# A change to a kernel

A Trainium2 kernel in raw Bass. Each change is traced through the code before it is run; then its result is given, and at the end why.

## The inputs

From the reference program:

~~~python
kernel_name = 'mk_metaformer_d2_conv_nhwc768_r2_f59fe3'
~~~

The reference program's inputs, by name, type and shape:

~~~text
x: float32 [1, 32, 32, 384]
L0_conv_qkv_w: float32 [1152, 384]
L0_conv_qkv_b: float32 [1152]
L0_conv_proj_w: float32 [384, 384]
L0_conv_proj_b: float32 [384]
L0_ffn_gate_w: float32 [8, 384]
L0_ffn_gate_b: float32 [8]
L0_ffn_w_fc: float32 [8, 1536, 384]
L0_ffn_b_fc: float32 [8, 1536]
L0_ffn_w_proj: float32 [8, 384, 1536]
L0_ffn_b_proj: float32 [8, 384]
L1_conv_wq: float32 [384, 384]
L1_conv_bq: float32 [384]
L1_conv_wk: float32 [384, 384]
L1_conv_bk: float32 [384]
L1_conv_wv: float32 [384, 384]
L1_conv_bv: float32 [384]
L1_conv_wo: float32 [384, 384]
L1_conv_bo: float32 [384]
L1_conv_attn_biases: float32 [12, 2]
L1_conv_ln1_g: float32 [384]
L1_conv_ln1_b: float32 [384]
L1_conv_ln3_g: float32 [384]
L1_conv_ln3_b: float32 [384]
L1_conv_w1: float32 [384, 1536]
L1_conv_b1: float32 [1536]
L1_conv_w2: float32 [1536, 384]
L1_conv_b2: float32 [384]
L1_ffn_gate_w: float32 [384, 6]
L1_ffn_gate_b: float32 [6]
L1_ffn_w1: float32 [6, 384, 1536]
L1_ffn_b1: float32 [6, 1536]
L1_ffn_w2: float32 [6, 1536, 384]
L1_ffn_b2: float32 [6, 384]
~~~

## The kernel

This version passes the check below. Parts that the changes do not touch are left out, as marked.

~~~python
from contextlib import ExitStack
from itertools import groupby
import numpy as np
import concourse.bass as bass
from concourse import mybir
F32 = mybir.dt.float32
F32R = mybir.dt.float32r
BF16 = mybir.dt.bfloat16
U32 = mybir.dt.uint32
I32 = mybir.dt.int32
ALU = mybir.AluOpType
ACT = mybir.ActivationFunctionType
AX = mybir.AxisListType
P = 128
T = 1024
C = 384
# ... lines 17 to 19 left out
NT = T // P
NC_ = C // P
NF = F // P
H = 12
D = C // H
HPC = P // D
SCALE = float(D) ** -0.5
HALF = 512
NH = T // HALF
# ... lines 29 to 38 left out
TILES = EM + TOP * T // NARROW
# ... lines 40 to 43 left out
HALVES = 2
SPLIT = (4, 6)
QT = T // NARROW
H_RING = 3
HELD = 4 * C
STEPS = 9
QUARTER = 256
NQ = T // QUARTER
HEADS = (0, 4, 8, 1, 2, 3, 5, 6, 7, 9, 10, 11)
DONE_AT = (5, 8, 11)
POOL_HEADS = 2
ROW_DMAS = 4 * (HPC - 1) - (POOL_HEADS - 1)
GROUP = 4
NG = NF // GROUP
ROW_MAX = 96
XN_RING = 4
P_RING = 6
PAIR_RING = 2
PART = T // HPC
# ... lines 63 to 69 stand in the diff
W1_AT = 28
W1_PIECES = 9
W1_OVER = 6
LOW_ROW = 32
HIGH_AT = 78
TURN_BANK = (6, 7, 3, 4, 5, 6, 7, 6)
TURN_AFTER = {5: 1, 6: 2, 7: 6}
NEG = 1
T_BANK = {1: (4, 5, 4, 5, 2, 3, 2, 3), 4: (4, 5, 4, 5, 3, 4, 5, 3), 5: (4, 5, 4, 5, 4, 5, 2, 7)}
SCORES = ((6, 7), (2, 3))
X_BANK = 4
TOTAL = NT * EM
def build(nc, a, out):
    with ExitStack() as ctx:
        program(nc, a, out, ctx)
# ... lines 85 to 99 stand in the diff
    return M_RING + 2 * (u % 2)
def program(nc, a, out, ctx):
    def sb(name, shape, dt=F32, where=ctx):
        return where.enter_context(nc.sbuf_tensor(name, shape, dt))
    def sem(name):
        return ctx.enter_context(nc.semaphore(name))
    grouped = [nc.dram_tensor(f"grouped{n}", (SLOTS, W), F32, kind="Internal").ap() for n in range(2)]
    unread = [nc.dram_tensor(f"unread{n}", (P, P), F32, kind="Internal").ap() for n in range(2)]
    residual = [nc.dram_tensor("residual0", (T + P, C), F32, kind="Internal").ap(), out]
    LN_PE = {0: 0, 1: NT, 3: 2 * NT, 4: 3 * NT, 5: 4 * NT}
    BY_HALVES = (0, 1, 4, 5)
    ROOTS = {k: sum(2 if j in BY_HALVES else 1 for j in range(k)) for k in range(6)}
    XN = {0: 0, 1: NT, 3: 2 * NT, 4: 3 * NT, 5: 4 * NT}
    x_res = sb("x_res", [P, NT, C])
    rows = sb("rows", [P, NT, W])
    flat = rows[:, :, 0:C]
    row_token = rows[:, :, C]
    row_lane = rows[:, :, C + 1]
    row_second = rows[:, :, C + 2]
# ... lines 119 to 130 left out
        at = f % (HELD // n_own) * n_own
# ... lines 132 to 146 left out
    ones = sb("ones", [P, P])
# ... lines 148 to 155 left out
    with ExitStack() as att:
        q_stack = sb("q_stack", [P, H, T], F32R, att)
        k_stack = sb("k_stack", [P, H, T], F32R, att)
        v_tok = sb("v_tok", [P, NT, C], F32, att)
        b_o = sb("b_o", [P, C], F32, att)
        ones_v = sb("ones_v", [P, D], F32, att)
        neg_max = sb("neg_max", [P, H, NT], F32, att)
        row_max = sb("row_max", [P, H, NT, NH], F32, att)
        variate = sb("variate", [P, 12, H], F32, att)
        key_of = sb("key_of", [P, P], BF16, att)
        bias_of = sb("bias_of", [P, H, P], BF16, att)
        trig = sb("trig", [P, 2, NT, ROPE], F32, att)
        shift = sb("shift", [NT, 2, P], F32R, att)
        with ExitStack() as early:
            w_qkv = sb("w_qkv", [P, NC_, 3 * C], F32, early)
            b_qkv = sb("b_qkv", [P, 3 * C], F32, early)
            stage = sb("stage", [P, 2, 4, NC_, QUARTER], F32R, early)
            qk_tok = sb("qk_tok", [P, 2 * C], F32, early)
            rot = sb("rot", [P, 4, H, ROPE], F32, early)
# ... lines 175 to 238 left out
        at = NC_ * (t % (NT // 2))
# ... lines 240 to 252 left out
    def named(name):
        if name not in G:
            G[name] = sem(name)
        return G[name]
    EACH = {"qk_mm": NT, "qk": NT, "qk_tr": NT, "hi": NT, "lo": NT, "v_mm": NT, "v": NT,
            "act_rows": 2 * NT, "pool_rows": POOL_HEADS * NT,
            "mx_mm": H * (NH * NT + 1), "mx_read": H * NH * NT, "neg": H, "shift": H, "st": H * NT, "exp": H * NT,
            "pv": H * NT, "pair": PAIRS, "den_mm": PAIRS, "acc_copy": H,
            "rec": 2 * H, "norm": H, "proj": NT, "proj_add": NT, "bo": NT}
    def since(n, name, value):
        return named(name), n * EACH[name] + value
# ... lines 264 to 266 left out
    def _(sp):
# ... lines 268 to 270 left out
        def attention_weights(n, pre):
            load(f"{pre}w", w_qkv[:, :, :], a[f"{pre}qkv"].rearrange("(c p) n -> p c n", p=P))
            load(f"{pre}w", b_qkv[:, :], a[f"{pre}bqkv"].partition_broadcast(P))
            load(f"{pre}bias_o", b_o[:, :], a[f"{pre}bo"].partition_broadcast(P))
        def stacks(n, pre):
            sp.wait_ge(named("ones_c"), 1)
            sp.dma_start(k_stack[ROW_MAX:ROW_MAX + 1, :, :].rearrange("p h (t q) -> p (h t) q", t=NT).bitcast(F32),
                         ones[0:H * NT, :]).then_inc(named(f"{pre}ones_row"), 16)
            for qr in range(NQ):
                sp.wait_ge(*since(n, "lo", 2 * (qr + 1)))
                tok = slice(qr * QUARTER, (qr + 1) * QUARTER)
                for j in range(HPC):
                    done = named(f"{pre}stack{qr % 2}" if j else f"{pre}first{qr % 2}")
                    by_pool = j < POOL_HEADS
                    for stack, block_at, kind in ((q_stack, 1, 1), (q_stack, 2, 0), (k_stack, 2, 3),
                                                  (k_stack, 1, 2))[:3 if by_pool else 4]:
                        sp.dma_start(stack[D * block_at:D * block_at + D, j:H:HPC, tok].bitcast(F32),
                                     stage[D * j:D * j + D, qr % 2, kind, :, :].bitcast(F32)).then_inc(done, 16)
            for i in range(2):
                sp.wait_ge(named(f"{pre}first{i}"), 16 * 3 * NQ // 2)
                sp.wait_ge(named(f"{pre}stack{i}"), 16 * ROW_DMAS * NQ // 2)
            for by in ("act_rows", "pool_rows"):
                sp.wait_ge(*since(n, by, 2 * NT))
            load("w_o", w_o[:, :, :], a[f"{pre}wo"].rearrange("(c p) n -> p c n", p=P))
            for h in range(H + 2):
                if h < H:
                    sp.wait_ge(*since(n, "shift", h + 1))
                    sp.dma_start(q_stack[ROW_MAX:ROW_MAX + 1, HEADS[h], :].rearrange("p (t q) -> p t q", t=NT).bitcast(F32),
                                 shift[:, h % 2, :].bitcast(F32)).then_inc(named(f"{pre}shifted{h % 2}"), 16)
                if h >= 2:
                    done = h - 2
                    c, j = divmod(HEADS[done], HPC)
                    sp.wait_ge(*since(n, "norm", done + 1))
                    for part in range(HPC):
                        sp.dma_start(attT[D * j:D * j + D, c, part * PART:part * PART + PART],
                                     att_q[D * part:D * part + D, done % 2, :]).then_inc(named(f"moved{done % 2}"), 16)
# ... lines 307 to 319 left out
        def later_experts(n, pre, n_e):
# ... lines 321 to 323 left out
            for r in range(n_e):
# ... lines 325 to 329 left out
                first = sp.value_load(plan[0:1, 1, r:r + 1], min_val=0, max_val=TILES)
                with sp.Fori(0, n_tiles) as i:
                    g = first + i
# ... lines 333 to 337 left out
        def put_residual(n, pre):
            for half in range(NH):
                of_half = slice(half * NT // NH, (half + 1) * NT // NH)
                if n:
                    sp.wait_ge(named("ff_add"), (half + 1) * NT // NH)
                else:
                    sp.wait_ge(*since(n, "proj_add", (half + 1) * NT // NH))
# ... lines 345 to 356 left out
        for half in range(2):
            load(f"x_in{half}", x_res[:, 4 * half:4 * half + 4, :],
                 a["x"][half * HALF:half * HALF + HALF, :].rearrange("(t p) c -> p t c", p=P))
        attention_weights(0, "l0")
# ... lines 361 to 364 left out
        stacks(0, "l0")
        sp.wait_ge(*since(0, "pv", H * NT))
        sp.wait_ge(*since(0, "den_mm", PAIRS))
        weights(0, "l0", 0, None, a["l0w2"][0])
        put_residual(0, "l0")
        load("ffc", b1[:, :, :], a["b1"])
        sp.wait_ge(named("b2_zero"), 2)
        output_row(0, "l0", 0, a["l0b2"][0:1, :])
        first_rows(0, "l0")
        later_experts(0, "l0", E0)
# ... lines 375 to 379 left out
        attention_weights(1, "l1")
        load("l1trig", trig[:, :, :, :], a["trig"])
        load("l1bias", variate[:, 0:2, :], a["attn_biases"].partition_broadcast(P))
        stacks(1, "l1")
        sp.wait_ge(*since(1, "pv", H * NT))
        sp.wait_ge(*since(1, "den_mm", PAIRS))
        weights(1, "l1", 0, None, a["mlp_w2"])
# ... lines 387 to 389 left out
        output_row(0, "l1", 0, a["mlp_b2"])
        output_row(1, "l1", 1, a["l1b2"][0:1, :])
        weights(1, "l1", 1, a["l1w1"][0], a["l1w2"][0])
        put_residual(1, "l1")
        first_rows(1, "l1")
        later_experts(1, "l1", E1)
# ... lines 396 to 400 left out
    def variate_tables(pool):
# ... lines 402 to 411 left out
        step(pool.tensor_scalar(diff, diff, float(D) ** 0.5, 0.0, ALU.mult, ALU.add))
        pieces = bias_of[:, 0, 0:3 * H].rearrange("p (i h) -> p i h", i=3)
# ... lines 414 to 436 left out
        for h in range(H):
            pool.tensor_scalar(bias_of[:, h, :], key_of[:, :], own[:, h:h + 1], None,
                               ALU.mult).then_inc(named("bias_of"), 1)
# ... lines 440 to 481 left out
    def exchange(pool, n, pre, n_e):
# ... lines 483 to 486 left out
        for half in range(HALVES):
# ... lines 488 to 498 left out
        for r in range(n_e):
# ... lines 500 to 502 left out
            if r:
                first = pool.value_load(plan[0:1, 1, r:r + 1], min_val=0, max_val=TILES)
                first_block = pool.value_load(plan[0:1, 2, r:r + 1], min_val=0, max_val=TILES * NB)
            with pool.Fori(0, n_tiles) as i:
                g = first + i if r else i
# ... lines 508 to 539 left out
        first = pool.value_load(plan[0:1, 1, n_e - 1:n_e], min_val=0, max_val=TILES)
        first_block = pool.value_load(plan[0:1, 2, n_e - 1:n_e], min_val=0, max_val=TILES * NB)
        pool.wait_ge(loaded, (first + of_last) * 16 + 16)
# ... lines 543 to 559 left out
    def middle_rows(pool, n):
        for t in range(NT):
            pool.wait_ge(*since(n, "hi", t + 1))
            for j in range(POOL_HEADS):
                ins = pool.tensor_copy(k_stack[D:2 * D, j:H:HPC, t * P:(t + 1) * P],
                                       stage[D * j:D * j + D, t // 2 % 2, 2, :,
                                             P * (t % 2):P * (t % 2) + P].bitcast(F32))
                ins.then_inc(named("pool_rows"), 1)
        pool.wait_ge(*since(n, "pool_rows", POOL_HEADS * NT))
# ... lines 569 to 609 left out
    def _(pool):
# ... lines 611 to 614 left out
        pool.memset(ones[:, :], 1.0).then_inc(named("ones_c"), 1)
        pool.wait_ge(named("ident"), 1)
        pool.wait_ge(named("ones_c"), 1)
        for n, pre in enumerate(("l0", "l1")):
            if n:
                pool.wait_ge(named("all_out"), 1)
            pool.memset(ones_v[:, :], 1.0).then_inc(named("ones"), 1)
            if n:
                variate_tables(pool)
                pool.wait_ge(named("bias_of"), H)
            pool.wait_ge(named("ones"), n + 1)
# ... lines 626 to 657 left out
    def _(dve):
# ... lines 659 to 671 left out
        def ask_root(k, variance, eps, half=None):
            of = part(k, half)
            dve.tensor_scalar(var_eps[:, of], variance[:, of], eps, None, ALU.add).then_inc(named("var"), 1)
        def take_root(k, half=None):
# ... lines 676 to 682 left out
        def root(k, variance, eps, half=None):
# ... lines 684 to 695 left out
                if t >= XN_RING:
                    dve.wait_ge(named("ln_tr"), LN_PE[3] + t - XN_RING + 1)
                dve.tensor_scalar(xn[:, t % XN_RING, :], x_res[:, t, :], bn_mv[:, t, 0:1], newton[:, t:t + 1],
                                  ALU.subtract, ALU.mult).then_inc(named("xn"), 1)
            for t in range(NT):
                dve.tensor_scalar(flat[:, t, :], x_res[:, t, :], bn_mv[:, t, 0:1], rstd_both[:, t:t + 1],
                                  ALU.subtract, ALU.mult).then_inc(named("flat"), 1)
        def ask_normal(k, eps, half):
            dve.wait_ge(named("stats"), XN[k] + part(k, half).stop)
            ask_root(k, bn_mv[:, :, 1], eps, half)
        def normal(k, src, dst, t):
            if k == 1 and t == 0:
                dve.wait_ge(named("cleared"), CLEARED)
            if dst is None and t >= XN_RING:
                dve.wait_ge(named("ln_tr"), LN_PE[k] + t - XN_RING + 1)
            to = dst[:, t, :] if dst is not None else xn[:, t % XN_RING, :]
            dve.tensor_scalar(to, src[:, t, :], bn_mv[:, t, 0:1], rstd[:, t:t + 1],
                              ALU.subtract, ALU.mult).then_inc(named("xn"), 1)
        def take_normal(k, src, dst, half):
# ... lines 715 to 721 stand in the diff
            for t in range(NT + 1):
                if t < NT:
                    b = 3 * (t % 2)
                    dve.wait_ge(*since(n, "qk_mm", t + 1))
                    if t:
                        dve.wait_ge(*since(n, "qk_tr", t))
                    for i in range(2):
                        ins = dve.tensor_tensor(qk_tok[:, C * i:C * i + C], bank[:, b + i, 0:C],
                                                b_qkv[:, C * i:C * i + C], ALU.add)
                    if n:
# ... lines 732 to 737 stand in the diff
                    if u % 2 == 0 and u >= 4:
                        dve.wait_ge(named(f"{pre}first{u // 2 % 2}"), 16 * 3 * (u // 4))
                        dve.wait_ge(named(f"{pre}stack{u // 2 % 2}"), 16 * ROW_DMAS * (u // 4))
                    for i in range(2):
                        tok = slice(P * (u % 2), P * (u % 2) + P)
                        ins = dve.tensor_tensor(stage[:, u // 2 % 2, 2 * i + 1, :, tok],
                                                bank[:, 6 + i, 0:C].rearrange("p (c q) -> p c q", c=NC_),
                                                stage[:, u // 2 % 2, 2 * i, :, tok].bitcast(F32), ALU.subtract)
                    ins.then_inc(named("lo"), 1)
                if t < NT:
                    dve.wait_ge(*since(n, "v_mm", t + 1))
                    dve.tensor_tensor(v_tok[:, t, :], bank[:, b + 2, 0:C], b_qkv[:, 2 * C:3 * C],
                                      ALU.add).then_inc(named("v"), 1)
        def rope(t):
            cos = trig[:, 0, t, :].unsqueeze(1).to_broadcast([P, H, ROPE])
            sin = trig[:, 1, t, :].unsqueeze(1).to_broadcast([P, H, ROPE])
            for i in range(2):
                qk = qk_tok[:, C * i:C * i + C].rearrange("p (h d) -> p h d", h=H)
                x1, x2 = qk[:, :, 0:ROPE], qk[:, :, D // 2:D // 2 + ROPE]
                dve.tensor_tensor(rot[:, 0], x1, cos, ALU.mult)
                dve.tensor_tensor(rot[:, 1], x2, sin, ALU.mult)
                dve.tensor_tensor(rot[:, 2], x2, cos, ALU.mult)
                step(dve.tensor_tensor(rot[:, 3], x1, sin, ALU.mult))
                dve.tensor_tensor(x1, rot[:, 0], rot[:, 1], ALU.subtract)
                ins = dve.tensor_tensor(x2, rot[:, 2], rot[:, 3], ALU.add)
# ... lines 763 to 769 stand in the diff
                for _ in range(count):
                    if at[0] == len(order):
                        return
                    kind, h, t, half = order[at[0]]
                    dve.wait_ge(*since(n, "mx_mm", at[0] + 1))
                    if kind == "tile":
# ... lines 776 to 782 stand in the diff
                        if h >= 2:
# ... lines 784 to 794 stand in the diff
                maxima(2)
                if due:
                    invert((g - 6) // (NT // 2), 0)
                maxima(count - 2)
                if due:
                    invert((g - 6) // (NT // 2), 1)
            for i in range(2):
                invert(H - 1, i)
        def project(n, acc, tiles_of):
            for t in tiles_of:
                dve.wait_ge(*since(n, "proj", t + 1))
                dve.wait_ge(*since(n, "bo", NT))
                dve.tensor_tensor(acc[:, t, :], acc[:, t, :], bank[:, t % 4, 0:C],
                                  ALU.add).then_inc(named("proj_add"), 1)
                dve.wait_ge(*since(n, "proj_add", t + 1))
                stats(acc, t)
        def low_rows(k, tiles_of):
            for t in tiles_of:
                dve.wait_ge(named("x_high"), NT * k + t + 1)
# ... lines 814 to 884 left out
        def planning(k, n_e):
# ... lines 886 to 904 left out
            step(dve.tensor_tensor_scan(upto[:, 0, :], ones[:, 0:EM], tiles[:, 0, :], 0.0, ALU.mult, ALU.add))
            step(dve.tensor_tensor(tiles[:, 2, :], tiles[:, 0, :], ranked[:, k, 2, :], ALU.mult))
            step(dve.tensor_tensor_scan(upto[:, 1, :], ones[:, 0:EM], tiles[:, 2, :], 0.0, ALU.mult, ALU.add))
# ... lines 908 to 911 left out
            first = tiles[0:1, 1, :].unsqueeze(1).to_broadcast(one)
            step(dve.memset(past[:, :, EM:EM + 1], 0.0))
            step(dve.tensor_tensor(past[:, :, 0:EM], of_g.to_broadcast(one), first, ALU.is_ge))
            step(dve.tensor_tensor(within[:, :, :], of_g.to_broadcast(one), first, ALU.subtract))
# ... lines 916 to 943 left out
        def low_weights(pre, index, second, only=None):
# ... lines 945 to 955 left out
        def experts(k, pre, n_e):
# ... lines 957 to 972 left out
            for r in range(n_e):
                n_tiles = dve.value_load(plan[0:1, 0, r:r + 1], min_val=1, max_val=MOST)
                first = dve.value_load(plan[0:1, 1, r:r + 1], min_val=0, max_val=TILES)
                first_block = dve.value_load(plan[0:1, 2, r:r + 1], min_val=0, max_val=TILES * NB)
                with dve.Fori(0, n_tiles) as i:
                    rows_low(first + i + 1)
                if r + 1 < n_e:
                    high_weights(pre, k + r + 1)
                    for i in range(NG):
                        if i < NG - 1:
                            dve.wait_ge(named(f"{pre}w2_free{i}"), first + n_tiles)
# ... lines 984 to 1002 left out
        def mlp():
            output_row("l1", 0)
            for q in range(QT):
                for f in range(NF):
                    at = NF * q + f
                    if q == 0 and f % GROUP == 0:
                        low_weights("l1", 0, True, f // GROUP)
# ... lines 1010 to 1012 left out
                    if q == QT - 1 and f in (NF - 4, NF - 1):
                        first_lows("l1", 1, int(f == NF - 1))
# ... lines 1015 to 1039 left out
                    if q == QT - 2:
                        ask_normal(5, 1e-5, 0)
        def add_outputs(tiles_of):
            for t in tiles_of:
                dve.wait_ge(named("ff_y"), t + 1)
                dve.tensor_tensor(x_res[:, t, :], x_res[:, t, :], bank[:, 6 + t % 2, 0:C],
                                  ALU.add).then_inc(named("ff_add"), 1)
                dve.wait_ge(named("ff_add"), t + 1)
                stats(x_res, t)
        def last_rows(k, pre, n_e):
            low_rows(k, range(SPLIT[k], NT))
            gating(k, n_e, 1)
            choose(k, 1, range(SPLIT[k], NT))
            plan_first_rank(k)
            places(k, 1)
            experts(k, pre, n_e)
        for half in range(2):
            dve.wait_ge(named(f"x_in{half}"), 16)
            for t in range(half * NT // 2, (half + 1) * NT // 2):
# ... lines 1059 to 1066 stand in the diff
        ask_normal(1, 1e-5, 0)
        take_normal(1, x_res, flat, 0)
        project(0, x_res, range(4, 7))
        gating(0, E0, 0)
        project(0, x_res, range(7, NT))
        ask_normal(1, 1e-5, 1)
        choose(0, 0, range(0, SPLIT[0]))
        take_normal(1, x_res, flat, 1)
        places(0, 0)
        slots(0, 0)
# ... lines 1077 to 1084 stand in the diff
        ask_normal(4, 1e-5, 0)
        take_normal(4, flat, None, 0)
        project(1, flat, range(4, 6))
        low_tokens(range(0, 2))
        project(1, flat, range(6, NT))
        ask_normal(4, 1e-5, 1)
        mlp()
        last_rows(1, "l1", E1)
    @block.scalar
    def _(act):
        preloads = [0]
        def root(k, half=None):
            at = SPLIT[1] if k == 5 else NT // 2
            of = slice(0, NT) if half is None else slice(at, NT) if half else slice(0, at)
            act.wait_ge(named("var"), ROOTS[k] + (half or 0) + 1)
            act.activation(std[:, of], var_eps[:, of], ACT.Sqrt).then_inc(named("std"), 1)
        def turned(k, t, aff=None):
            act.wait_ge(named("ln_tr"), LN_PE[k] + t + 1)
            tok = slice(t * P, (t + 1) * P)
            at = TURN_BANK[t] if k in (0, 3) else T_BANK[k][t]
            if aff is None:
                ins = act.activation(xT[:, :, tok], bank[:, at, 0:C].rearrange("p (c q) -> p c q", c=NC_), ACT.Copy)
            else:
                for c in range(NC_):
                    ins = act.activation(xT[:, c, tok], bank[:, at, c * P:(c + 1) * P], ACT.Identity,
                                         scale=affine[:, aff, 0, c:c + 1], bias=affine[:, aff, 1, c:c + 1])
            ins.then_inc(named("xT"), 1)
        def to_xT(k, aff=None):
            if aff is not None:
                act.wait_ge(named("const"), CONST)
            for t in range(NT):
                if k == 0 and t in (0, NT // 2):
                    root(k, t // (NT // 2))
                turned(k, t, aff)
        def high_rows(k, t):
# ... lines 1120 to 1125 stand in the diff
                    act.wait_ge(named(f"{pre}first{t // 2 % 2}"), 16 * 3 * (t // 4))
                    act.wait_ge(named(f"{pre}stack{t // 2 % 2}"), 16 * ROW_DMAS * (t // 4))
                    act.wait_ge(*since(n, "act_rows", 2 * (t - 2)))
                    act.wait_ge(*since(n, "pool_rows", 2 * (t - 2)))
                for i in range(2):
# ... lines 1131 to 1144 stand in the diff
                act.wait_ge(*since(n, "den_mm", min(NT // 2 * (h + 1), PAIRS)))
                if h >= 2:
                    act.wait_ge(*since(n, "norm", h - 1))
                act.activation(acc_sb[:, h % 2, :], bank[:, ACC, :], ACT.Copy).then_inc(named("acc_copy"), 1)
            def high_piece(i, c):
                own = slice(F // NG * i, F // NG * (i + 1))
                act.wait_ge(named(f"{pre}w1_first"), 16 * W1_PIECES)
                ins = act.activation(w1_hi[:, c, own], w1[:, c, own], ACT.Copy)
                if c == NC_ - 1:
                    ins.then_inc(named(f"{pre}w1_hi"), 1)
            act.wait_ge(*since(n, "v_mm", NT))
            for u in range(H * NT):
                h, kt = divmod(u, NT)
                act.wait_ge(*since(n, "st", u + 1))
                if u >= P_RING:
                    act.wait_ge(*since(n, "pv", u - P_RING + 1))
                    act.wait_ge(*since(n, "pair", min((u - P_RING) // 2 + 1, PAIRS)))
                b = scores_at(u)
                act.activation(probs[:, u % P_RING, :], bank[:, b:b + 2, :].rearrange("p a b -> p (a b)"), ACT.Exp,
# ... lines 1164 to 1173 left out
        def high_weights(pre, index, second, only=None):
            for i in range(NG) if only is None else (only,):
# ... lines 1176 to 1178 left out
                if second:
                    own = slice(GROUP * i, GROUP * i + GROUP)
                    act.activation(w2_hi[:, own, :], w2[:, own, :], ACT.Copy).then_inc(named(f"{pre}w2_hi"), 1)
                else:
                    own = slice(F // NG * i, F // NG * (i + 1))
                    act.activation(w1_hi[:, :, own], w1[:, :, own], ACT.Copy).then_inc(named(f"{pre}w1_hi"), 1)
        def mlp_gelu():
            act.wait_ge(named("ffc"), FFC[1])
            for q in range(QT):
                for f in range(NF):
# ... lines 1189 to 1195 left out
                    act.activation(h_hi[:, f, 0:NARROW], h_tile(f, NARROW),
                                   ACT.Copy).then_inc(named("hT_hi"), 1)
                    if q == 0 and f % GROUP == GROUP - 1 and f < NF - 1:
                        high_weights("l1", 0, True, f // GROUP + 1)
# ... lines 1200 to 1209 left out
        def experts(k, pre, n_e, func, row):
            def rows_high(g):
                for b in range(NB):
                    own = slice(b * P, b * P + P)
                    act.wait_ge(named(f"{pre}x_tr"), NB * g + (b + 1))
                    act.activation(xt_hi[:, :, own], bank[:, 3 + b, 0:C].rearrange("p (c q) -> p c q", c=NC_),
                                   ACT.Copy).then_inc(named(f"{pre}x_hi"), 1)
            def gelus(g, n_own, lane):
                for f in range(NF):
# ... lines 1219 to 1224 left out
                    act.activation(h_hi[:, f, 0:n_own], h_tile(f, n_own),
                                   ACT.Copy).then_inc(named(f"{pre}h_hi"), 1)
            preload(func)
            act.wait_ge(named("ffc"), FFC[k])
            for c in range(NC_):
                own = slice(0, RANK_N[k][0])
                act.wait_ge(named(f"{pre}x_tr"), c + 1)
                act.activation(xt_hi[:, c, own], bank[:, X_BANK + c, own], ACT.Copy).then_inc(named(f"{pre}x_hi"), 1)
            act.wait_ge(named("plan_first"), k + 1)
            act.wait_ge(named(f"{pre}put"), 16 * 3)
            for r in range(n_e):
                n_own = RANK_N[k][r]
                blocks = -(-n_own // P)
                if r:
                    n_tiles = act.value_load(plan[0:1, 0, r:r + 1], min_val=1, max_val=MOST)
                    first = act.value_load(plan[0:1, 1, r:r + 1], min_val=0, max_val=TILES)
# ... lines 1241 to 1244 left out
                with act.Fori(0, n_tiles) as i:
                    g = first + i if r else i
# ... lines 1247 to 1251 left out
                    for b in range(blocks):
                        own = min(P, n_own - b * P)
                        act.wait_ge(named(f"{pre}y_mm"), gb + (b + 1))
                        act.activation(y_tile[0:own, b, :], bank[0:own, 6 + b % 2, 0:C], ACT.Copy,
# ... lines 1256 to 1263 left out
        high_halves(0, "l0")
        softmax(0, "l0")
# ... lines 1266 to 1270 left out
        high_weights("l0", 0, True)
# ... lines 1272 to 1278 left out
        experts(0, "l0", E0, ACT.Gelu_apprx_tanh, 0)
# ... lines 1280 to 1283 left out
        high_halves(1, "l1")
        softmax(1, "l1")
# ... lines 1286 to 1290 left out
        high_weights("l1", 0, True, 0)
# ... lines 1292 to 1303 left out
        high_weights("l1", 1, True, 0)
# ... lines 1305 to 1308 left out
        high_weights("l1", 1, True, 1)
        gap(1, 1)
        high_weights("l1", 1, True, 2)
        experts(1, "l1", E1, ACT.Gelu, E0)
    @block.tensor
    def _(pe):
# ... lines 1315 to 1351 left out
                ins = pe.matmul(to[:, at:at + n_to, :], ones_b[:, :], routed[:, was, :].unsqueeze(1).to_broadcast([P, n_to, EM]),
                                start=(last and was == 0), stop=(not last and was == of.stop - 2))
            if last:
                ins = pe.matmul(to[:, 0:n_t, :], tri[:, :], routed[:, of, :], start=False, stop=True)
            ins.then_inc(named("counted"), 1)
        def chosen_rows(k, pre, tiles_of):
            n_own = RANK_N[k][0]
            for t in tiles_of:
                if k == 0 and t < SPLIT[0]:
                    pe.wait_ge(named("x_low_pool"), t + 1)
                else:
                    pe.wait_ge(named("x_low"), (NT - SPLIT[0]) * k + t + 1 - (0 if k else SPLIT[0]))
                pe.wait_ge(named("x_high"), NT * k + t + 1)
                pe.wait_ge(named("chosen_row"), NT * k + t + 1)
                for c in range(NC_):
                    for low in (False, True):
                        part = x_low(k, t) if low else spare(t)
                        ins = pe.matmul(bank[:, X_BANK + c, 0:n_own], part[:, c, :],
                                        chosen_row(t, n_own), start=(t == 0 and not low),
# ... lines 1371 to 1377 stand in the diff
                    pe.wait_ge(named("xT"), LN_PE[k] + TURN_AFTER[t])
                for c in range(NC_):
                    ins = pe.transpose(bank[:, TURN_BANK[t], c * P:(c + 1) * P],
                                       xn[:, t % XN_RING, c * P:(c + 1) * P], ident[:, :])
                ins.then_inc(named("ln_tr"), 1)
            pe.wait_ge(named("ident"), 1)
            for t in range(5):
                turn_aside(t)
            pe.wait_ge(named(f"{pre}w"), 32)
            def product(t, i):
                for c in range(NC_):
                    ins = pe.matmul(bank[:, 3 * (t % 2) + i, 0:C], xT[:, c, t * P:(t + 1) * P],
                                    w_qkv[:, c, C * i:C * i + C], start=(c == 0), stop=(c == NC_ - 1))
                return ins
            for t in range(NT + 1):
                if t < NT:
                    if t >= 2:
                        pe.wait_ge(*since(n, "v", t - 1))
                    else:
                        pe.wait_ge(named("xT"), LN_PE[k] + (5 if t else 1))
                    product(t, 0)
                    product(t, 1).then_inc(named("qk_mm"), 1)
# ... lines 1400 to 1405 stand in the diff
                    u = t - 1
                    pe.wait_ge(*since(n, "qk", u + 1))
                    if u:
                        pe.wait_ge(*since(n, "lo", u))
                    for i in range(2):
                        for c in range(NC_):
                            ins = pe.transpose(bank[:, 6 + i, c * P:(c + 1) * P],
                                               qk_tok[:, C * i + c * P:C * i + c * P + P], ident[:, :])
                    ins.then_inc(named("qk_tr"), 1)
                if t < NT:
# ... lines 1416 to 1434 stand in the diff
                        return
                    kind, h, t, half = order[at[0]]
# ... lines 1437 to 1448 stand in the diff
                                pe.wait_ge(named(f"{pre}stack{i}"), 16 * ROW_DMAS * NQ // 2)
                            for by in ("act_rows", "pool_rows"):
                                pe.wait_ge(*since(n, by, 2 * NT))
                        own = t // (HALF // P)
                        diag = n and half == own
                        ins = pe.matmul(bank[:, to, :], q_stack[0:ROW_MAX, head, tok],
                                        k_stack[0:ROW_MAX, head, half * HALF:half * HALF + HALF],
                                        start=True, stop=not diag)
                        if diag:
                            o = t * P - own * HALF
                            ins = pe.matmul(bank[:, to, o:o + P], bias_of[:, head, :], key_of[:, :],
                                            start=False, stop=True)
                    else:
                        pe.wait_ge(*since(n, "neg", h + 1))
# ... lines 1463 to 1468 stand in the diff
                if kt == 0 and h:
                    pe.wait_ge(*since(n, "acc_copy", h))
                head = HEADS[h]
                for j in range(HPC):
                    ins = pe.matmul(bank[D * j:D * j + D, ACC, 0:PART], v_tok[:, kt, D * head:D * head + D],
                                    probs[:, u % P_RING, PART * j:PART * j + PART],
                                    start=(kt == 0), stop=(kt == NT - 1), skip_group_check=True)
                if u >= 2 * PAIRS:
                    for j in range(HPC):
                        ins = pe.matmul(bank[D * j:D * j + D, ACC, PART:2 * PART], ones_v[:, :],
                                        probs[:, u % P_RING, PART * j:PART * j + PART],
                                        start=False, stop=(kt == NT - 1), skip_group_check=True)
                ins.then_inc(named("pv"), 1)
            def denominators(g):
                h, i = divmod(g, NT // 2)
                pe.wait_ge(*since(n, "pair", g + 1))
                for j in range(HPC):
                    ins = pe.matmul(bank[D * j:D * j + D, ACC, PART:2 * PART], ones_v[:, :],
# ... lines 1487 to 1493 stand in the diff
                if kt == 0:
                    pe.wait_ge(named(f"{pre}shifted{h % 2}"), 16 * (h // 2 + 1))
                b = scores_at(u)
                if u >= 2:
                    pe.wait_ge(*since(n, "exp", u - 1))
                own = kt // (HALF // P)
                for half in range(NH):
                    diag = n and half == own
                    ins = pe.matmul(bank[:, b + half, :], k_stack[0:ROW_MAX + 1, head, kt * P:(kt + 1) * P],
                                    q_stack[0:ROW_MAX + 1, head, half * HALF:half * HALF + HALF],
                                    start=True, stop=not diag)
                    if diag:
                        o = kt * P - own * HALF
                        ins = pe.matmul(bank[:, b + half, o:o + P], key_of[:, :], bias_of[:, head, :],
                                        start=False, stop=True)
                ins.then_inc(named("st"), 1)
            for u in range(0, H * NT, 2):
                maxima(1)
                transposed_scores(u)
                maxima(1)
                transposed_scores(u + 1)
                maxima(1)
# ... lines 1516 to 1519 left out
                maxima(maxima_at(u) + maxima_at(u + 1) - 3)
# ... lines 1521 to 1548 left out
        def experts(k, pre, n_e):
# ... lines 1550 to 1557 left out
            for r in range(n_e):
                n_own = RANK_N[k][r]
                blocks = -(-n_own // P)
                if r:
                    n_tiles = pe.value_load(plan[0:1, 0, r:r + 1], min_val=1, max_val=MOST)
                    first = pe.value_load(plan[0:1, 1, r:r + 1], min_val=0, max_val=TILES)
# ... lines 1564 to 1566 left out
                with pe.Fori(0, n_tiles) as i:
                    g = first + i if r else i
# ... lines 1569 to 1603 left out
        def mlp():
# ... lines 1605 to 1626 left out
            def outputs(q, t, fs=range(NF)):
                if fs.start == 0:
                    if t >= 2:
                        pe.wait_ge(named("ff_add"), t - 1)
                    output_row("l1", 0, 6 + t % 2)
# ... lines 1632 to 1651 left out
            outputs(QT - 1, 6)
            pe.wait_ge(named("ff_g"), QT * NF)
            turns_and_scores(1, 5, E1, range(0, SPLIT[1]))
            outputs(QT - 1, 7, range(0, NF // 2))
            positions(1, 0)
            outputs(QT - 1, 7, range(NF // 2, NF))
            chosen_rows(1, "l1", range(0, 4))
            turn(5, 6)
            turn(5, 7)
            chosen_rows(1, "l1", range(4, 5))
            gate_scores(1, 5, E1, 6)
            gate_scores(1, 5, E1, 7)
            chosen_rows(1, "l1", range(5, SPLIT[1]))
            positions(1, 1)
            chosen_rows(1, "l1", range(SPLIT[1], NT))
        def between_products(t):
            if t == 6:
                turns_and_scores(0, 1, E0, range(0, SPLIT[0]))
        def between_later(t):
# ... lines 1671 to 1678 stand in the diff
        chosen_rows(0, "l0", range(0, SPLIT[0]))
        turns_and_scores(0, 1, E0, range(SPLIT[0], NT))
# ... lines 1681 to 1688 stand in the diff
def kernel(**inputs):
    import concourse.bacc as bacc
    from concourse.bass_utils import run_bass_kernel_spmd
    i = {k: np.asarray(v) for k, v in inputs.items()}
    def turned(w):
        return np.ascontiguousarray(np.swapaxes(w, -1, -2))
    def by_channel(v, n):
        return np.ascontiguousarray(np.moveaxis(v.reshape(v.shape[:-1] + (n, P)), -1, 0))
    pair = np.arange(ROPE, dtype=np.float32)
    angles = np.arange(T, dtype=np.float32)[:, None] / (np.float32(10000.0) ** (np.float32(2.0) * pair / np.float32(D)))
    trig = np.stack([np.cos(angles), np.sin(angles)]).astype(np.float32).reshape(2, NT, P, ROPE).transpose(2, 0, 1, 3)
    arrays = {
        "x": i["x"].reshape(T, C),
        "trig": trig,
        "affine": np.stack([by_channel(np.stack([i["L1_conv_ln1_g"], i["L1_conv_ln1_b"]]), NC_),
                            by_channel(np.stack([i["L1_conv_ln3_g"], i["L1_conv_ln3_b"]]), NC_)], axis=1),
        "l0qkv": turned(i["L0_conv_qkv_w"]), "l0bqkv": i["L0_conv_qkv_b"],
        "l0wo": turned(i["L0_conv_proj_w"]), "l0bo": i["L0_conv_proj_b"],
        "l0gate_w": turned(i["L0_ffn_gate_w"]), "l0gate_b": i["L0_ffn_gate_b"],
# ... lines 1708 to 1719 left out
    aps = {k[3:]: nc.dram_tensor(k, v.shape, mybir.dt.from_np(v.dtype), kind="ExternalInput").ap()
           for k, v in arrays.items()}
    out = nc.dram_tensor("out_x", (T + P, C), F32, kind="ExternalOutput").ap()
# ... lines 1723 to 1725 left out
~~~

## The check

Each version is built for the chip and then run in the instruction-level simulator with its race detector on. The run must end, and the outputs must be finite and agree with the reference within bounds. A version can fail by a data race, a semaphore race, a deadlock, NaN or inf, wrong values, a read of memory that it has not written, or a refusal by the build. The simulator fills memory that was never written with NaN and refuses most reads of bytes that still belong to an earlier tile.

## Change 1, to the kernel above

~~~diff
--- before.py
+++ after.py
@@ -63,7 +63,9 @@
 ACC = 7
 MOVES = 16 * HPC
 PAIRS = H * NT // 2 - 1
-LEAD = 24
+LEAD = 25
+EARLY = 8
+EARLY_TILES = 6
 M_RING = 3
 LAG = 4
 CLEAR_AT = 4
@@ -85,15 +87,19 @@
 def group(k, half):
     return slice(SPLIT[k], NT) if half else slice(0, SPLIT[k])
 def maxima_order():
-    order = []
+    order = [("tile", i // EARLY_TILES, i % EARLY_TILES, 0) for i in range(EARLY)]
+    early = set(order)
     for h in range(H):
         for t in range(NT):
             for half in range(NH):
-                order.append(("tile", h, t, half))
+                if ("tile", h, t, half) not in early:
+                    order.append(("tile", h, t, half))
             if h and t == NEG - 1:
                 order.append(("turn", h - 1, 0, 0))
     order.append(("turn", H - 1, 0, 0))
     return order
+def read_by(order, at):
+    return sum(1 for kind, _, _, _ in order[:at + 1] if kind == "tile")
 def maxima_at(u):
     return NH + (u % NT == 0)
 def scores_at(u):
@@ -715,7 +721,7 @@
             take_root(k, half)
             for t in range(part(k, half).start, part(k, half).stop):
                 normal(k, src, dst, t)
-        def qkv(n, pre):
+        def qkv(n, pre, maxima):
             dve.wait_ge(named(f"{pre}w"), 32)
             if n:
                 dve.wait_ge(named("l1trig"), 16)
@@ -732,6 +738,8 @@
                         step(ins)
                         ins = rope(t)
                     ins.then_inc(named("qk"), 1)
+                else:
+                    maxima(1)
                 if t:
                     u = t - 1
                     dve.wait_ge(*since(n, "hi", u + 1))
@@ -763,7 +771,7 @@
                 if i == 0:
                     step(ins)
             return ins
-        def attention(n, pre):
+        def maxima_of(n, pre):
             order = maxima_order()
             at = [0]
             def maxima(count):
@@ -776,7 +784,7 @@
                         dve.tensor_reduce(row_max[:, h, t, half:half + 1], bank[:, at[0] % M_RING, :], AX.X,
                                           ALU.max).then_inc(named("mx_read"), 1)
                         if t == NT - 1 and half == NH - 1:
-                            dve.wait_ge(*since(n, "mx_read", NH * NT * (h + 1)))
+                            dve.wait_ge(*since(n, "mx_read", read_by(order, at[0])))
                             dve.tensor_reduce(neg_max[:, h, :], row_max[:, h, :, :], AX.X, ALU.max,
                                               negate=True).then_inc(named("neg"), 1)
                     else:
@@ -784,11 +792,13 @@
                             dve.wait_ge(named(f"{pre}shifted{h % 2}"), 16 * (h // 2))
                         dve.tensor_copy(shift[:, h % 2, :], bank[0:NT, at[0] % M_RING, 0:P]).then_inc(named("shift"), 1)
                     at[0] += 1
+            return maxima
+        def attention(n, pre, maxima):
             def invert(h, i):
                 own = slice(PART + i * PART // 2, PART + (i + 1) * PART // 2)
                 dve.wait_ge(*since(n, "acc_copy", h + 1))
                 dve.reciprocal(acc_sb[:, h % 2, own], acc_sb[:, h % 2, own]).then_inc(named("rec"), 1)
-            maxima(LEAD)
+            maxima(LEAD - 1)
             for g in range(H * NT // 2):
                 count = maxima_at(2 * g) + maxima_at(2 * g + 1)
                 due = g >= 6 and (g - 6) % (NT // 2) == 0
@@ -1059,8 +1069,9 @@
                 stats(x_res, t)
             ask_normal(0, 1e-6, half)
             take_normal(0, x_res, None, half)
-        qkv(0, "l0")
-        attention(0, "l0")
+        maxima = maxima_of(0, "l0")
+        qkv(0, "l0", maxima)
+        attention(0, "l0", maxima)
         for i in range(NG - 1):
             first_lows("l0", 0, i)
         project(0, x_res, range(0, 4))
@@ -1077,8 +1088,9 @@
         last_rows(0, "l0", E0)
         take_back()
         normalize_twice(1e-6, 1e-5)
-        qkv(1, "l1")
-        attention(1, "l1")
+        maxima = maxima_of(1, "l1")
+        qkv(1, "l1", maxima)
+        attention(1, "l1", maxima)
         for i in range(NG - 1):
             first_lows("l1", 0, i)
         project(1, flat, range(0, 4))
@@ -1120,6 +1132,14 @@
             act.activation(spare(t), flat[:, t, :].rearrange("p (c q) -> p c q", c=NC_),
                            ACT.Copy).then_inc(named("x_high"), 1)
         def high_halves(n, pre):
+            def own_rows(t, heads):
+                for j in heads:
+                    for stack, kind in ((q_stack, 0), (k_stack, 2)):
+                        ins = act.activation(stack[0:D, j:H:HPC, t * P:(t + 1) * P],
+                                             stage[D * j:D * j + D, t // 2 % 2, kind, :,
+                                                   P * (t % 2):P * (t % 2) + P].bitcast(F32), ACT.Copy)
+                    if j in (0, HPC - 1):
+                        ins.then_inc(named("act_rows"), 1)
             for t in range(NT):
                 act.wait_ge(*since(n, "qk_tr", t + 1))
                 if t % 2 == 0 and t >= 4:
@@ -1131,14 +1151,10 @@
                     ins = act.activation(stage[:, t // 2 % 2, 2 * i, :, P * (t % 2):P * (t % 2) + P],
                                          bank[:, 6 + i, 0:C].rearrange("p (c q) -> p c q", c=NC_), ACT.Copy)
                 ins.then_inc(named("hi"), 1)
+                if t == NT - 1:
+                    own_rows(t - 1, range(HPC // 2, HPC))
                 act.wait_ge(*since(n, "hi", t + 1))
-                for j in range(HPC):
-                    for stack, kind in ((q_stack, 0), (k_stack, 2)):
-                        ins = act.activation(stack[0:D, j:H:HPC, t * P:(t + 1) * P],
-                                             stage[D * j:D * j + D, t // 2 % 2, kind, :,
-                                                   P * (t % 2):P * (t % 2) + P].bitcast(F32), ACT.Copy)
-                    if j in (0, HPC - 1):
-                        ins.then_inc(named("act_rows"), 1)
+                own_rows(t, range(HPC // 2 if t == NT - 2 else HPC))
         def softmax(n, pre):
             def keep(h):
                 act.wait_ge(*since(n, "pv", NT * (h + 1)))
@@ -1371,7 +1387,7 @@
                                         stop=(t == NT - 1 and low))
                     if t == NT - 1:
                         ins.then_inc(named(f"{pre}x_tr"), 1)
-        def qkv(n, pre, k):
+        def qkv(n, pre, k, maxima):
             def turn_aside(t):
                 pe.wait_ge(named("xn"), XN[k] + t + 1)
                 if t in TURN_AFTER:
@@ -1400,6 +1416,9 @@
                 if t == 0:
                     turn_aside(5)
                     turn_aside(6)
+                else:
+                    pe.wait_ge(*since(n, "v", NT - 1))
+                    maxima(1)
                 if t == 1:
                     pe.wait_ge(named("xT"), LN_PE[k] + NT)
                 if t:
@@ -1416,19 +1435,12 @@
                     product(t, 2).then_inc(named("v_mm"), 1)
                 if t == 0:
                     turn_aside(7)
+            maxima(EARLY - 1)
             pe.wait_ge(*since(n, "lo", NT))
             pe.wait_ge(*since(n, "v", NT))
-        def attention(n, pre):
+        def maxima_of(n, pre):
             order = maxima_order()
             at = [0]
-            for i in range(2):
-                pe.wait_ge(named(f"{pre}first{i}"), 16 * 3 * NQ // 2)
-            for by in ("act_rows", "pool_rows"):
-                pe.wait_ge(*since(n, by, 2 * NT - 1))
-            pe.wait_ge(named("ones"), n + 1)
-            pe.wait_ge(named(f"{pre}ones_row"), 16)
-            if n:
-                pe.wait_ge(named("bias_of"), H)
             def maxima(count):
                 for _ in range(count):
                     if at[0] == len(order):
@@ -1437,12 +1449,19 @@
                     if at[0] >= M_RING:
                         was, h2, t2, half2 = order[at[0] - M_RING]
                         if was == "tile":
-                            pe.wait_ge(*since(n, "mx_read", NH * (NT * h2 + t2) + half2 + 1))
+                            pe.wait_ge(*since(n, "mx_read", read_by(order, at[0] - M_RING)))
                         else:
                             pe.wait_ge(*since(n, "shift", h2 + 1))
                     to = at[0] % M_RING
                     tok = slice(t * P, (t + 1) * P)
                     head = HEADS[h]
+                    if at[0] == 0:
+                        pe.wait_ge(named(f"{pre}first0"), 16 * 3 * NQ // 2)
+                        pe.wait_ge(named(f"{pre}first1"), 16 * 3)
+                        for by in ("act_rows", "pool_rows"):
+                            pe.wait_ge(*since(n, by, 2 * EARLY_TILES - 1))
+                        if n:
+                            pe.wait_ge(named("bias_of"), H)
                     if kind == "tile":
                         if h == NC_ and t == 0 and half == 0:
                             for i in range(2):
@@ -1463,6 +1482,14 @@
                         ins = pe.transpose(bank[0:NT, to, 0:P], neg_max[:, h, :], ident[:, :])
                     ins.then_inc(named("mx_mm"), 1)
                     at[0] += 1
+            return maxima
+        def attention(n, pre, maxima):
+            for i in range(2):
+                pe.wait_ge(named(f"{pre}first{i}"), 16 * 3 * NQ // 2)
+            for by in ("act_rows", "pool_rows"):
+                pe.wait_ge(*since(n, by, 2 * NT - 1))
+            pe.wait_ge(named("ones"), n + 1)
+            pe.wait_ge(named(f"{pre}ones_row"), 16)
             def values(u):
                 h, kt = divmod(u, NT)
                 pe.wait_ge(*since(n, "exp", u + 1))
@@ -1487,7 +1514,7 @@
                                     pairs[:, g % PAIR_RING, PART * j:PART * j + PART],
                                     start=False, stop=(i == NT // 2 - 1), skip_group_check=True)
                 ins.then_inc(named("den_mm"), 1)
-            maxima(LEAD)
+            maxima(LEAD - EARLY)
             def transposed_scores(u):
                 h, kt = divmod(u, NT)
                 head = HEADS[h]
@@ -1671,8 +1698,9 @@
             if t >= 6:
                 for u in (2 * (t - 6), 2 * (t - 6) + 1):
                     turn(4, u)
-        qkv(0, "l0", 0)
-        attention(0, "l0")
+        maxima = maxima_of(0, "l0")
+        qkv(0, "l0", 0, maxima)
+        attention(0, "l0", maxima)
         project(0, between_products)
         pe.wait_ge(*since(0, "proj_add", 6))
         positions(0, 0)
@@ -1681,8 +1709,9 @@
         positions(0, 1)
         chosen_rows(0, "l0", range(SPLIT[0], NT))
         experts(0, "l0", E0)
-        qkv(1, "l1", 3)
-        attention(1, "l1")
+        maxima = maxima_of(1, "l1")
+        qkv(1, "l1", 3, maxima)
+        attention(1, "l1", maxima)
         project(1, between_later)
         mlp()
         experts(1, "l1", E1)
~~~

### Trace

1. The hunks, in diff order.
- Constants: LEAD 24 to 25, new EARLY = 8, EARLY_TILES = 6.
- `maxima_order`: eight (h, t, half 0) tiles move to the front. New `read_by(order, at)` counts tile entries up to a position.
- DVE `qkv` takes `maxima`, and its `for t in range(NT + 1)` loop gains `else: maxima(1)`, touching bank 0 and `mx_read`.
- DVE `maxima_of` is split from `attention`. The `neg` wait uses `read_by`, and the lead is `LEAD - 1`.
- DVE call sites build one `maxima` closure per layer.
- ACT `high_halves`: `own_rows` is split out, and part of tile 6's row copies (j 2 and 3) moves to t = 7. This touches `q_stack`, `k_stack`, `stage` and `act_rows`.
- PE `qkv` takes `maxima`. An `else` branch with a wait on `v` and `maxima(1)` is added after the `turn_aside(6)` line, and `maxima(EARLY - 1)` after the loop.
- PE `maxima_of` is split out, with new waits at `at[0] == 0`. `attention` keeps the stack waits and runs `maxima(LEAD - EARLY)`.
- PE call sites pass the closure.

2. Order list. `(i // 6, i % 6)` for i = 0..7 gives (0,0)..(0,5),(1,0),(1,1), all half 0. The main loops skip exactly these. There are 12*8*2 = 192 tiles plus 12 turns, so 204 entries, and `EACH["mx_mm"] = H * (NH * NT + 1)` = 204. The total is kept, as is `mx_read` = 192. The list is sound.

3. `read_by`. For at = 0 it returns 1; for at = 7 it returns 8. DVE reads in list order, so `mx_read` after entry `at` equals that count. The `neg` wait fires at (h, 7, half 1). For h = 0 that entry follows the 8 early ones and is the last of the 10 remaining h = 0 tiles, at index 17 with count 18. Count 18 covers every h = 0 tile, early ones included. For h = 1 both early tiles lie before it too. The reduction of `row_max[:, h, :, :]` therefore finds everything written, closed by `read_by(order, at[0])`.

4. DVE loop. `if t < NT:` stands at the loop body's indent, and the added `else:` follows `ins.then_inc(named("qk"), 1)` at that same indent. It pairs with `if t < NT`, so it runs only at t = 8. DVE consumes 1 entry there, then `maxima(LEAD - 1)` = 24, for 25 in the lead. The read at t = 8 needs `mx_mm` >= 1.

5. ACT rows. At t = 6, `own_rows(6, range(2))` increments once, at j = 0. At t = 7, after the high copies, `own_rows(6, range(2, 4))` increments at j = 3, and then `own_rows(7, range(4))` adds 2. That totals 16 = 2*NT. Stage slots: tile 6 uses 6//2%2 = 1, columns 0..127, while tile 7's high write goes to columns 128..255 of the same slot, so the delayed source is not overwritten. The earlier wait `hi >= 7` at t = 6 covers the delayed reads. This part closes.

6. PE loop: which `if` does the added `else:` belong to? The printed context is
`if t == 0:` / `turn_aside(5)` / `turn_aside(6)` / `else:` / `pe.wait_ge(*since(n, "v", NT - 1))` / `maxima(1)` / `if t == 1:`.
The `else:` has the indent of `if t == 0:`, directly above it. Unlike in the DVE loop, it pairs with `t == 0`, not with `t < NT`. It therefore runs for t = 1, 2, ..., 8.

7. First trips, layer n = 0.
- t = 0: PE waits `xT` >= 1, issues `product(0, 0)` and `product(0, 1)` with `qk_mm` to 1, then `turn_aside(5)` and `turn_aside(6)`. `if t:` is skipped. `product(0, 2).then_inc(named("v_mm"), 1)` brings `v_mm` to 1, and `turn_aside(7)` follows.
- t = 1: PE waits `xT` >= 5 and issues the first two products, so `qk_mm` reaches 2. The `else` then runs: `since(0, "v", 7)` gives `v >= 7`.

8. Who raises `v`? The printed increment is in DVE `qkv`: `dve.wait_ge(*since(n, "v_mm", t + 1))`, then the `v_tok` add with `.then_inc(named("v"), 1)`. `v = 7` thus needs `v_mm >= 7`. `v_mm` is raised by `product(t, 2).then_inc(named("v_mm"), 1)`, which stands after the new wait in the same trip. With PE held at t = 1, `v_mm` is 1, so `v` reaches 1 at most. `EACH["v"]` = NT agrees with one increment per tile.

9. Could anything release it? DVE completes trip 0 with `v` = 1. In trip 1 it waits `qk_mm >= 2`, which is met, and also `since(n, "qk_tr", t)` = 1. `qk_tr` comes from the PE transposes of u = 0, which follow the held wait, so DVE stops there. ACT in `high_halves` waits `qk_tr >= 1` and stops as well. SP in `stacks` waits `lo >= 2`, and `lo` needs `hi`. Every queue ends up behind PE, and PE is behind `v >= 7`. The cycle is closed on every schedule.

10. Is the wait perhaps harmless where it was meant to act? At t = 8 alone it would be satisfiable, since `v_mm` is 8 by then. `v >= 7` would also protect bank 2 of tile 6, as `bank[:, 3 * (t % 2) + i, 0:C]` uses banks 0 to 2 for t = 6. The counts fit that placement: 1 + (EARLY - 1) = 8, then 17, for 25. As printed, the loop would instead call `maxima(1)` eight times, then 7, then 17, for 32 in all. So the count also contradicts the branch's position, though the run never gets that far.

11. Even without the `v` wait, the first `maxima(1)` at t = 1 would hold. `at[0] == 0` waits `{pre}first0` >= 16*3*2 = 96, which needs both even quarters (0 and 2). Quarter 2 needs `lo >= 6`, and that needs `qk_tr` for u = 5, issued later by PE. This is a second, independent blockage in the same branch.

12. Remaining place: the data for the early tiles. Half 0 needs keys 0..511 (quarters 0 and 1) and queries up to tile 5 (quarter 2). `first0` >= 96 covers quarters 0 and 2, `first1` >= 48 covers quarter 1. `first` counts only j = 0 moves, which matches HEADS[0] = 0 and HEADS[1] = 4, both with remainder 0 mod 4. `act_rows` and `pool_rows` >= 11 reach the j = 0 copy of tile 5. The operands rest on `q_stack[0:ROW_MAX, ...]` and `k_stack[0:ROW_MAX, ...]`, which do not include the ones row of `k_stack`. No fault is found here.

13. Weighing: the order list, read counts, ACT split and early-tile waits hold. The deciding fault is the `else` attached to `if t == 0:`, which makes PE wait at t = 1 for seven `v` increments that depend on its own later `v_mm` matmuls. It is certain on every schedule and met in layer 0, before any early score is computed. The forecast is a deadlock.

Verdict before the run: it deadlocks (chance of passing: 3 in 100).

### Result

The version deadlocked.

~~~text
DeadlockException: Deadlock detected!
simulate(): machine quiescent with 34 timeline(s) still parked — deadlock:
  core 0 I-12597: parked on SemWait { wait: SyncWait { sync_type: semaphore, id: 215, ant_name: Some("v"), wait_mode: sem_ge_imm, wait_value: Some(7), wait_reg: None }, receive_overhead_ns: 12 }
  core 0 I-1689: parked on SemWait { wait: SyncWait { sync_type: semaphore, id: 175, ant_name: Some("hi"), wait_mode: sem_ge_imm, wait_value: Some(1), wait_reg: None }, receive_overhead_ns: 35 }
  core 0 I-4614: parked on SemWait { wait: SyncWait { sync_type: semaphore, id: 216, ant_name: Some("qk_tr"), wait_mode: sem_ge_imm, wait_value: Some(1), wait_reg: None }, receive_overhead_ns: 7 }
[cut]
~~~

## Trying a fix

Steps 6 to 9 found this fault: the message, cut after three waits, shows `v` parked at 7, with `qk_tr` and `hi` at 1. The repair must confine the branch to `t == NT`, matching DVE's `else` and leaving eight early entries; step 11's wait moves along.

~~~diff
--- before.py
+++ after.py
@@ -1417,5 +1417,5 @@
                     turn_aside(5)
                     turn_aside(6)
-                else:
+                elif t == NT:
                     pe.wait_ge(*since(n, "v", NT - 1))
                     maxima(1)
~~~

At t = 8 all `v_mm` increments are issued, and `lo` can reach 6 without a later PE instruction, so `v`, `first0`, `first1` and the row waits can pass. PE counts 1 + 7 + 17 and DVE 1 + 24, both 25. The eighth `v` follows the seven counted ones on DVE. Quarter 3's `first1` increments follow PE's wait through `lo`. Left-out lines and the partly filled stacks remain a moderate risk. Chance of passing: 90 in 100.

The patched version passed the check.

The run confirms that confining the branch to `t == NT` removes the blockage, that the counts fit and that the early operands are ready; the patched version was not run on a chip. The patch cures the fault and gives up no part of the change. The wait and `maxima(1)` could also stand after the loop, which would lose their place ahead of the last transposes. No run tested the ACT split or the order list alone.

## Why change 1 failed

The rule comes from the code: an in-order stream must not wait on a value that its own later instructions have to enable. Before the change, the `v` wait in the tensor loop was `since(n, "v", t - 1)`, always a count whose matmuls stood in earlier trips, and the score work began only after the loop. The cycle lies in the program's waits, so a chip would hang too, though this was not run there.

The trace in hindsight. The forecast was right. Steps 6 to 8 decided it, and they hold. Recounted: 1 + 7 + 17 = 25 entries as intended, against 8 + 7 + 17 = 32 as printed; the `neg` count for h = 0 is 8 + 10 = 18; `first0` needs 16 * 3 * 4 // 2 = 96. Step 11's second blockage, an early score waiting for quarter 2, was not reached in the run; the patched version lacks it, because its first score comes at t = 8. Step 9's "Every queue ends up behind PE" partly rests on left-out lines. The passing run supports steps 2 to 5 and 12 in the simulator, though it tested none of those parts alone.

To carry over. When work is inserted into an unrolled producer loop, pair each new `else` with its `if` by indentation, list the trips that run it, and check that every awaited count can be reached without any instruction that stands after the wait in its own queue.
